# A change to a kernel

A Trainium2 kernel in raw Bass. Each change is traced through the code before it is run; then its result is given, and at the end why.

## The kernel

This version passes the check below. Parts that the changes do not touch are left out, as marked.

~~~python
from contextlib import ExitStack
from itertools import product as product_of
import concourse.bass as bass
from concourse import mybir
F32 = mybir.dt.float32
F32R = mybir.dt.float32r
I32 = mybir.dt.int32
ALU = mybir.AluOpType
ACT = mybir.ActivationFunctionType
AX = mybir.AxisListType.X
P = 128
EPS = 1e-5
# ... lines 13 to 18 left out
def now(eng, value):
    eng.compute_val(value)
    return value
def wait_first(eng, static, sem, value):
    value = now(eng, value)
    eng.wait_ge(*static)
    eng.wait_ge(sem, value)
class Events:
    def __init__(self, sem, names):
        self.sem, self.names, self.done = sem, names.split(), []
    def start(self, eng):
        eng.sem_inc(self.sem, 1)
# ... lines 31 to 34 left out
    def tick(self, name):
        assert self.names[len(self.done) % len(self.names)] == name, (self.names, self.done, name)
        self.done.append(name)
# ... lines 38 to 48 left out
        self.scored = sem(f"{name}_scored")
        self.maxed = sem(f"{name}_maxed")
        self.negated = sem(f"{name}_negated")
        self.parted = sem(f"{name}_parted")
        self.turned = sem(f"{name}_turned")
        self.rows = sem(f"{name}_rows")
        self.st = sem(f"{name}_st")
        self.exp = sem(f"{name}_exp")
        self.pv = sem(f"{name}_pv")
        self.os = sem(f"{name}_os")
def chain(*threads):
    for thread in threads:
        yield from thread
# ... lines 62 to 80 stand in the diff
        side = post(r - 2, last) if p else iter(())
        steps(side, LEAD_POST * p)
# ... lines 83 to 93 stand in the diff
    with fori(2, n - 1) as r:
        round_(r)
    round_(n - 1, ahead=False)
    round_(n, b=False, ahead=False, last=True)
    round_(n + 1, b=False, l=False, d=False, ahead=False, last=True)
def layers(nc, a, out, scratch, sem, ident, ones, cst, logits, bank):
    B, S, D = a["x"].shape
    NE, _, FD = a["L0_ffn_w1"].shape
    DC, FC = D // P, FD // P
    assert S == 2 * P and DC == 2 and FC == 8 and B % NE == 0
    x_d = a["x"].rearrange("b (t p) d -> b p t d", p=P)
    ctx_d = a["ctx_1024"].rearrange("b (t p) d -> b p t d", p=P)
# ... lines 106 to 109 left out
    with ExitStack() as stack:
        def sb(name, shape, dt=F32):
            return stack.enter_context(nc.sbuf_tensor(name, shape, dt))
        def tile(name, dt=F32):
            return sb(name, [P, 2, D], dt)
# ... lines 115 to 117 left out
        wr = sb("wr", [P, DC, NE])
        cols, b1T = sb("cols", [P, 24]), sb("b1T", [P, B, FC])
        rowA, rowbvC, rowu, rowbvD, rowboD, rowg2, rowb2 = (
            sb(n, [P, 1, D]) for n in ("rowA", "rowbvC", "rowu", "rowbvD", "rowboD", "rowg2", "rowb2"))
        qkbias = sb("qkbias", [P, 4])
        bqbk = sb("bqbk", [P, 1])
# ... lines 124 to 130 left out
        diag = sb("diag", [P, 2, P])
        bn, mv = sb("bn", [P, 2, 6]), sb("mv", [P, 2, 2])
        uw, rr = sb("uw", [P, 4]), sb("rr", [P, 4])
        st = sb("st", [P, 20])
        W1, W2, B2 = sb("W1", [P, DC, FD]), sb("W2", [P, FC, D]), sb("B2", [P, 1, D])
        HT = sb("HT", [P, FC, 2 * P])
        KS = HT[:, :, :].rearrange("p (c g) t -> p c g t", c=DC)
        KSs = HT
        QS = {8: sb("QS0", [P, 8, D], F32R), 16: sb("QS1", [P, 8, D], F32R)}
        KM = {8: sb("KM0", [P, 8, 4, D], F32R), 16: sb("KM1", [P, 8, 2, D], F32R)}
        MX, MH, MT = sb("MX", [P, 2, 2, 4]), sb("MH", [P, 2, 2, 4], F32R), sb("MT", [P, 2, 2, P])
        PT = sb("PT", [P, 8, 2, D])
        VA = {w: sb(f"VA{w}", [P, 2, D // w * (w + 1) + SLOT - w - 1]) for w in (8, 16)}
        OS = sb("OS", [P, 8, D])
        rh = sb("rh", [P, 4, 4, 4])
        raw = {n: PT[:, i, :, :] for i, n in enumerate(("WqA", "WkA", "WvA", "WoA", "WqC", "WkC"))}
        vecs, b1rows = OS[0:24, 0, 0:P], OS[:, 1, 0:P]
        PART_RESTS = {"k": (False, False, True), "q": (False, True, False)}
        def stacked(width, w, part, g):
            stack_ = KS if w == "k" else QS[width][:, :, :].rearrange("p (c g) t -> p c g t", c=DC)
# ... lines 151 to 154 left out
        NZERO = 16 * slots_d.shape[0]
# ... lines 156 to 167 left out
        s_x, s_cxA, s_cxC, s_w, s_store = (sem(n) for n in ("s_x", "s_cxA", "s_cxC", "s_w", "s_store"))
# ... lines 169 to 172 left out
        pe = {"A": Events(sem("pe_A"), "nT cxT qT s pT cT o"),
              "B1": Events(sem("pe_B1"), "nT k q v"), "HB": Events(sem("pe_HB"), "os0 os1 os2 os3"),
              "B2": Events(sem("pe_B2"), "aoT wo xfT f0 f1 f2 f3 y"),
# ... lines 176 to 178 left out
        dve = {"A": Events(sem("dve_A"), "bn mv uw n cxT max nb pT rs x"),
               "B1": Events(sem("dve_B1"), "bn mv uw y n kl ql v"), "HB": Events(sem("dve_HB"), "rh0 os0 rh1 os1 rh2 os2 rh3 os3"),
               "B2": Events(sem("dve_B2"), "aoT xf xfT x"),
# ... lines 182 to 184 left out
        pool = {"A": Events(sem("pool_A"), "r xb"), "B1": Events(sem("pool_B1"), "r"), "HB": Events(sem("pool_HB"), "x1 y"),
                "B2": Events(sem("pool_B2"), "xb"), "C": Events(sem("pool_C"), "r xb prT"), "D1": Events(sem("pool_D1"), "r yb"),
                "D2": Events(sem("pool_D2"), "r g h2 res")}
        act = {"A": Events(sem("act_A"), "nT qT exp cT"), "B1": Events(sem("act_B1"), "zT kh qh mask0 mask1"),
               "B2": Events(sem("act_B2"), "f0 f1 f2 f3"), "C": Events(sem("act_C"), "nT qT exp pn cT"),
# ... lines 190 to 198 left out
        loads += [(vecs[2 * i:2 * i + 2, :], a[n].rearrange("(c p) -> c p", p=P)) for i, n in enumerate(COLS)]
        loads += [(b1rows[r * NE * FC:(r + 1) * NE * FC, :], a["L0_ffn_b1"].rearrange("e (f p) -> (e f) p", p=P)) for r in range(B // NE)]
        loads += [(t[:, 0, :], a[n].partition_broadcast(P)) for t, n in (
# ... lines 202 to 207 left out
        def _(sp):
# ... lines 209 to 212 left out
            def load_w(b):
                e = now(sp, b % NE)
                sp.dma_start(W1[:, :, :], w1_d[e]).then_inc(s_w, 16)
                sp.dma_start(W2[:, :, :], w2_d[e]).then_inc(s_w, 16)
                sp.dma_start(B2[:, 0, :], a["L0_ffn_b2"][e].partition_broadcast(P)).then_inc(s_w, 16)
            def ready(table, part, rnd, name):
                value = now(sp, table[part].at(rnd, name))
# ... lines 220 to 228 left out
            for i in range(slots_d.shape[0]):
                sp.dma_start(slots_d[i], zeros[:, 0:4 * ROW]).then_inc(s_zero, 16)
            sp.wait_ge(s_zero, NZERO)
            sp.sem_inc(s_store, 16)
            def stacks(part, s, width, b):
                for w in "kq":
                    now(sp, b)
                    ready(act, part, b, w + "h")
                    for part_, rest in enumerate(PART_RESTS[w]):
                        for g in range(4) if not rest else ():
                            dst, src = stacked(width, w, part_, g)
                            sp.dma_start(dst, src).then_inc(s_stack[s, w], 16)
            def lin1(b):
                first = isinstance(b, int) and b == 0
                yield from idle(6)
                if not first:
                    ready(pe, "A", b, "cT")
                    load_cx(now(sp, b - 1), s_cxC)
# ... lines 247 to 257 left out
            def lin2(b, more):
                yield from idle(6)
                if not (isinstance(b, int) and b == B - 1):
                    nb = now(sp, b + 1)
                    ready(pe, "B2", b, "y")
                    ready(pool, "B2", b, "xb")
# ... lines 264 to 267 left out
                if more:
                    nb = now(sp, b + 2)
# ... lines 270 to 278 left out
            def post(b, last):
                yield from idle(2)
                ready(pool, "D2", b, "h2")
                sp.dma_start(tok_d[now(sp, b)], H2[:, :, :]).then_inc(s_store, 16)
                ready(pool, "D2", b, "res")
                sp.dma_start(res_d[now(sp, b)], RES[:, :, :]).then_inc(s_store, 16)
                yield
                yield from idle(2)
            schedule(sp.Fori, B, lin1, lin2, post, lambda b: idle(HEADS_B), lambda b: idle(HEADS_D), lambda b: None, lambda b: None)
            sp.wait_ge(s_store, 16 + B * 32)
        @block.gpsimd
        def _(g):
# ... lines 291 to 313 left out
            def lin1(b):
# ... lines 315 to 317 left out
                g.tensor_tensor(XB[:, :, :], X0[:, :, :], row(rowA), ALU.add).then_inc(*pool["A"].tick("xb"))
# ... lines 319 to 326 left out
            def heads_b(b):
                yield from idle(HEADS_B - 1)
                if not (isinstance(b, int) and b == 0):
                    ready(dve["B2"].sem, dve["B2"].at(b - 1, "x"))
                ready(dve["B1"].sem, dve["B1"].at(b, "n"))
                g.tensor_copy(X1c[:, :, :], X1[:, :, :]).then_inc(*pool["HB"].tick("x1"))
                g.tensor_copy(Yc[:, :, :], Y[:, :, :]).then_inc(*pool["HB"].tick("y"))
                yield
            def lin2(b, more):
                yield from idle(3)
                ready(s_w, b * 48 + 48)
                ready(pool["HB"].sem, pool["HB"].at(b, "x1"))
                ready(pool["D2"].sem, pool["D2"].before(b))
                g.tensor_tensor(XB[:, :, :], X1c[:, :, :], row(B2), ALU.add).then_inc(*pool["B2"].tick("xb"))
# ... lines 341 to 345 left out
                g.tensor_tensor(XB[:, :, :], X2[:, :, :], row(rowbvC), ALU.add).then_inc(*pool["C"].tick("xb"))
# ... lines 347 to 355 left out
                g.tensor_tensor(YB[:, :, :], YD[:, :, :], row(rowboD), ALU.add).then_inc(*pool["D1"].tick("yb"))
# ... lines 357 to 361 left out
            def post(b, last):
# ... lines 363 to 369 left out
                g.tensor_tensor(H2[:, :, :], XB[:, :, :], row(rowb2), ALU.add).then_inc(*pool["D2"].tick("h2"))
                g.tensor_tensor(RES[:, :, :], X3[:, :, :], XP[:, :, :], ALU.add).then_inc(*pool["D2"].tick("res"))
                yield
                yield from idle(2)
            schedule(g.Fori, B, lin1, lin2, post, heads_b, lambda b: idle(HEADS_D), lambda b: None, lambda b: None)
        @block.tensor
        def _(t):
            mm = t.matmul
# ... lines 378 to 384 left out
            def product(b, lhsT, rhs, m=2, last=True):
                for o in range(m):
                    for c in range(2):
                        i = mm(halves(b)[:, o, :], lhsT[:, c, o * P:(o + 1) * P], rhs[:, c, :], start=c == 0, stop=last and c == 1)
# ... lines 389 to 398 left out
            for o in range(2):
                for c in range(2):
                    mm(bank[0][:, NV + o:NV + 1 + o], raw["WkA"][:, c, o * P:(o + 1) * P], col("L0_xattn_bq", c), start=c == 0, stop=c == 1)
                for c in range(2):
                    i = mm(bank[0][:, NV + 2 + o:NV + 3 + o], cxT[:, c, o * P:(o + 1) * P], col("L1_xattn_bq", c), start=c == 0, stop=c == 1)
            i.then_inc(s_setpe, 1)
            for c in range(2):
                i = mm(bank[1][:, 0:1], col("L1_xattn_bq", c).broadcast_to([P, P]), col("L1_xattn_bk", c), start=c == 0, stop=c == 1)
            i.then_inc(s_setpe, 1)
            for c in range(2):
                i = mm(bank[2][:, 0:D], col("L0_xattn_bv", c).broadcast_to([P, P]), nT[:, c, :], start=c == 0, stop=c == 1)
            i.then_inc(s_setpe, 1)
            for c in range(2):
                i = mm(bank[3][:, 0:D], col("L1_xattn_bk", c).broadcast_to([P, P]), qT[:, c, :], start=c == 0, stop=c == 1)
# ... lines 413 to 416 left out
            def heads(part, before, s, h, b):
                V, K, Q, per = VA[h.width], KM[h.width], QS[h.width], h.width + 1
                base = {n: now(t, b * v) for n, v in dict(scored=h.slots * h.units, head=h.heads, slot=h.slots, group=h.groups).items()}
                for i, p in product_of(range(h.slots + 3), range(h.pairs)):
# ... lines 421 to 426 left out
                    if i < h.slots:
                        for u in range(2 * p, 2 * p + 2):
# ... lines 429 to 432 left out
                            mm(halves(n % 2), Q[0:MROW, i, r * P:(r + 1) * P], K[0:MROW, i, 2 * pair:2 * pair + 2, :], start=True, stop=True).then_inc(h.scored, 1)
# ... lines 434 to 440 left out
                    if 2 <= i <= h.slots + 1:
# ... lines 442 to 444 left out
                        for j in range(2 * p, 2 * p + 2):
                            n = slot * h.nh + j
                            if n >= 2:
                                t.wait_ge(h.exp, base["head"] + (n - 1))
                            for kc in range(2):
                                x = mm(halves(2 + n % 2)[:, kc, :], K[:, slot, j, kc * P:(kc + 1) * P], Q[:, slot, :], start=True, stop=True)
                            x.then_inc(h.st, 1)
                    if i >= 3 and p == h.pairs - 1 and (i - 2) * h.nh % 4 == 0:
                        grp = (i - 2) * h.nh // 4 - 1
                        t.wait_ge(h.exp, base["head"] + 4 * (grp + 1))
# ... lines 455 to 516 left out
            def lin2(b, more):
# ... lines 518 to 524 left out
                wait(t, dve, "B2", b, "aoT")
                product(7, AOT, wB["wo"]).then_inc(*E.tick("wo"))
                yield
                wait(t, dve, "B2", b, "xf")
                turn(6, XF).then_inc(*E.tick("xfT"))
                yield
                wait(t, dve, "B2", b, "xfT")
                t.wait_ge(s_w, b * 48 + 48)
                for k in range(4):
                    if k >= 2:
                        wait(t, act, "B2", b, f"f{k - 2}")
                    product(7 - k % 2, W1[:, :, 2 * k * P:], XFT).then_inc(*E.tick(f"f{k}"))
                    if k % 2:
                        yield
                wait(t, act, "B2", b, "f3")
# ... lines 540 to 611 left out
            schedule(t.Fori, B, lin1, lin2, post, lambda b: heads("HB", "B1", "B", h0, b), lambda b: heads("HD", "D1", "D", h1, b), lambda b: None, lambda b: None)
        @block.vector
        def _(v):
# ... lines 615 to 623 left out
            v.tensor_copy(b1T[:, :, :].rearrange("p b f -> p (b f)"), bank[1][:, 0:P]).then_inc(s_set, 1)
            for n, (dst, b) in enumerate(((nT, 2), (qT, 3), (cxT, 4))):
                v.wait_ge(s_setpe, 2 + n)
                v.tensor_copy(dst[:, :, :], halves(b)).then_inc(s_set, 1)
            for n, (dst, b) in enumerate(((MA, 5), (WA, 6), (MC, 7))):
# ... lines 629 to 635 left out
            v.tensor_tensor(rowA[:, 0, :], bank[2][:, 0:D], rowA[:, 0, :], ALU.add).then_inc(s_set, 1)
# ... lines 637 to 641 left out
            def moments(part, X, b):
# ... lines 643 to 651 left out
                v.tensor_scalar(uw[:, 0:2], mv[:, :, 1], EPS, None, ALU.add)
                v.tensor_scalar(uw[:, 2:4], mv[:, :, 1], 1.0 + EPS, EPS * EPS, ALU.mult, ALU.add).then_inc(*E.tick("uw"))
            def norm(dst, X, k):
                for r in range(2):
                    x = v.tensor_scalar(dst[:, r, :], X[:, r, :], mv[:, r, 0:1], rr[:, k + r:k + r + 1], ALU.subtract, ALU.mult)
                return x
            def take(part, bnk, dst, b, name):
                wait(v, pe, part, b, name)
                v.tensor_copy(dst[:, :, :], halves(bnk)).then_inc(*dve[part].tick(name))
            def rests(part, b, qbank, kbank, bias):
                for n, bnk, head, rest, name in (("k", kbank, KH, KL, "L1_ffn_bk"), ("q", qbank, QH, QL, "L1_ffn_bq")):
                    wait(v, act, part, b, n + "h")
                    if bias:
                        for c in range(2):
                            x = v.scalar_tensor_tensor(rest[:, c, :], halves(bnk)[:, c, :], col(name, c), head[:, c, :].bitcast(F32), ALU.add, ALU.subtract)
                    else:
                        x = v.tensor_tensor(rest, halves(bnk), head.bitcast(F32), ALU.subtract)
                    x.then_inc(*dve[part].tick(n + "l"))
            def values(part, b, w, bnk, bias):
                wait(v, pe, part, b, "v")
                for r in range(2):
                    dst = VA[w][:, r, 0:D // w * (w + 1)].rearrange("p (h d) -> p h d", d=w + 1)[:, :, 0:w]
                    src = halves(bnk)[:, r, :].rearrange("p (h d) -> p h d", d=w)
                    if bias:
                        x = v.tensor_tensor(dst, src, rowbvD[:, 0, :].rearrange("p (h d) -> p h d", d=w), ALU.add)
# ... lines 677 to 679 left out
            def heads(part, h, b):
                E, Q = dve[part], QS[h.width]
                base = {n: now(v, b * k) for n, k in dict(scored=h.slots * h.units, slot=h.slots).items()}
                for i, p in product_of(range(h.slots + 3), range(h.pairs)):
# ... lines 684 to 692 left out
                    if i < h.slots and p == h.pairs - 1:
# ... lines 694 to 699 left out
                        v.scalar_tensor_tensor(MT[:, i % 2, :, MROW + 4:MROW + 4 + h.nh], MX[:, i % 2, :, 0:h.nh], -1.0,
                                               MH[:, i % 2, :, 0:h.nh].bitcast(F32), ALU.mult, ALU.subtract).then_inc(h.parted, 1)
# ... lines 702 to 712 left out
            def lin1(b):
# ... lines 714 to 720 left out
                take("A", 7, cxT, b, "cxT")
# ... lines 722 to 728 left out
                take("A", 6, pT, b, "pT")
# ... lines 730 to 732 left out
                v.wait_ge(pool["HB"].sem, pool["HB"].before(b))
# ... lines 734 to 736 left out
                for r in range(2):
                    x = v.scalar_tensor_tensor(X1[:, r, :], halves(6)[:, r, :], st[:, 6 + r:7 + r], XB[:, r, :], ALU.mult, ALU.add)
# ... lines 739 to 752 left out
            def lin2(b, more):
                E = dve["B2"]
                take("B2", 6, AOT, b, "aoT")
                yield
                wait(v, pe, "B2", b, "wo")
                wait(v, pool, "HB", b, "y")
                v.wait_ge(pool["D2"].sem, pool["D2"].before(b))
                v.tensor_tensor(XF[:, :, :], halves(7), Yc[:, :, :], ALU.add).then_inc(*E.tick("xf"))
                yield
                take("B2", 6, XFT, b, "xfT")
                yield
                yield from idle(3)
                wait(v, pe, "B2", b, "y")
                wait(v, pool, "B2", b, "xb")
                v.tensor_tensor(X2[:, :, :], halves(7), XB[:, :, :], ALU.add).then_inc(*E.tick("x"))
                wait(v, dve, "B2", b, "x")
# ... lines 769 to 774 left out
                take("C", 7, cxT, b, "cxT")
                yield
                wait(v, dve, "C", b, "n")
                for r in range(2):
                    x = v.tensor_tensor_reduce(out=PR[:, r, :], in0=N[:, r, :], in1=rowu[:, 0, :], scale=1.0, scalar=0.0,
                                               op0=ALU.mult, op1=ALU.add, accum_out=st[:, 10 + r:11 + r])
                x.then_inc(*E.tick("c0"))
                wait(v, dve, "C", b, "c0")
                v.tensor_scalar(st[:, 10:12], st[:, 10:12], bqbk[:, 0:1], None, ALU.add).then_inc(*E.tick("c"))
# ... lines 784 to 789 left out
                v.tensor_tensor(st[:, 12:14], st[:, 12:14], st[:, 10:12], ALU.add).then_inc(*E.tick("mxc"))
                wait(v, dve, "C", b, "mxc")
                v.tensor_tensor(st[:, 2:4], st[:, 10:12], st[:, 12:14], ALU.subtract).then_inc(*E.tick("nb"))
                yield
                wait(v, act, "C", b, "pn")
                v.tensor_tensor(st[:, 14:16], st[:, 4:6], st[:, 8:10], ALU.add).then_inc(*E.tick("z"))
# ... lines 796 to 800 left out
                take("C", 7, pT, b, "pT")
# ... lines 802 to 806 left out
                for r in range(2):
                    x = v.scalar_tensor_tensor(X3[:, r, :], halves(7)[:, r, :], st[:, 6 + r:7 + r], XB[:, r, :], ALU.mult, ALU.add)
# ... lines 809 to 822 left out
            def post(b, last):
                E = dve["D2"]
                take("D2", 6, AOTD, b, "aoT")
# ... lines 826 to 828 left out
                v.tensor_tensor(XP[:, :, :], halves(7), YB[:, :, :], ALU.add).then_inc(*E.tick("xp"))
# ... lines 830 to 836 left out
                for c in range(2):
                    x = v.tensor_scalar(H2T[:, c, :], halves(6)[:, c, :], col("L1_ffn_ln2_g", c), col("L1_ffn_ln2_b", c), ALU.mult, ALU.add)
# ... lines 839 to 841 left out
                v.tensor_copy(logits[:, bass.ts(b, 2), :], bank[7][:, 0:2 * NE].rearrange("p (t e) -> p t e", t=2)).then_inc(*E.tick("lg"))
                yield
            schedule(v.Fori, B, lin1, lin2, post, lambda b: heads("HB", h0, b), lambda b: heads("HD", h1, b), lambda b: None, lambda b: None)
        @block.scalar
        def _(s_):
            s_.wait_ge(s_set, NSET)
            for events in act.values():
                events.start(s_)
            def take(part, bnk, dst, b, name, tick=None):
                wait(s_, pe, part, b, name)
                s_.activation(dst[:, :, :], halves(bnk), ACT.Copy).then_inc(*act[part].tick(tick or name))
            def take_cols(part, bnk, dst, b, name, tick, scale=None, bias=None):
                wait(s_, pe, part, b, name)
                for c in range(2):
                    kw = {} if scale is None else {"scale": col(scale, c)}
                    x = s_.activation(dst[:, c, :], halves(bnk)[:, c, :], ACT.Identity, bias=bias(c), **kw)
                x.then_inc(*act[part].tick(tick))
            def masks(part, s, w, b):
                s_.wait_ge(s_stack[s, "k"], b * STACKED + STACKED)
                s_.wait_ge(s_rests[s, "k"], b * RESTED + RESTED)
                for half in range(2):
                    for j in range(SLOT // w):
                        x = s_.activation(KM[w][0:MROW, 4 * half:4 * half + 4, j, :], KSs[0:MROW, 4 * half:4 * half + 4, :], ACT.Copy,
                                          scale=cst[0:MROW, C_MASK[w] + j:C_MASK[w] + j + 1])
                    x.then_inc(*act[part].tick(f"mask{half}"))
            def heads(n_steps, h, b):
                base = {n: now(s_, b * k) for n, k in dict(head=h.heads, group=h.groups).items()}
                def outputs(grp):
                    s_.wait_ge(h.pv, base["group"] + (grp + 1))
                    s_.activation(OS[:, grp, :], bank[4][:, 0:D], ACT.Copy).then_inc(h.os, 1)
                for i, p in product_of(range(h.slots + 3), range(h.pairs)):
                    for j in range(2 * p, 2 * p + 2) if 2 <= i <= h.slots + 1 else ():
                        n = (i - 2) * h.nh + j
                        s_.wait_ge(h.st, base["head"] + (n + 1))
                        if n >= 8:
                            s_.wait_ge(h.pv, base["group"] + (n // 4 - 1))
                        s_.activation(PT[:, n % 8, :, :], halves(2 + n % 2), ACT.Exp, scale=h.scale).then_inc(h.exp, 1)
# ... lines 879 to 882 left out
            def lin1(b):
                yield from idle(2)
                take("A", 6, nT, b, "nT")
                yield
                take_cols("A", 6, qT, b, "qT", "qT", bias=lambda c: qkbias[:, c:c + 1])
                yield
                wait(s_, dve, "A", b, "nb")
                for r in range(2):
                    x = s_.activation(PR[:, r, :], halves(7)[:, r, :], ACT.Exp, bias=st[:, 2 + r:3 + r], scale=float(D) ** -0.5, accum_out=st[:, 4 + r:5 + r])
# ... lines 892 to 894 left out
                take("A", 7, cT, b, "cT")
# ... lines 896 to 899 left out
                take("B1", 7, KH, b, "k", "kh")
                take("B1", 6, QH, b, "q", "qh")
                yield
                yield
            def lin2(b, more):
                yield from idle(3)
                for k in range(4):
                    for f in (2 * k, 2 * k + 1):
                        if f % 2 == 0:
                            wait_first(s_, (s_set, NSET), pe["B2"].sem, pe["B2"].at(b, f"f{k}"))
                        x = s_.activation(HT[:, f, :], halves(7 - k % 2)[:, f % 2, :], ACT.Gelu, bias=b1T[:, bass.ts(b, 1), f])
                    x.then_inc(*act["B2"].tick(f"f{k}"))
# ... lines 912 to 914 left out
                take("C", 6, nT, b, "nT")
                yield
                take_cols("C", 6, qT, b, "qT", "qT", bias=lambda c: qkbias[:, 2 + c:3 + c])
                yield
                wait(s_, dve, "C", b, "nb")
                for r in range(2):
                    x = s_.activation(PR[:, r, :], halves(6)[:, r, :], ACT.Exp, bias=st[:, 2 + r:3 + r], accum_out=st[:, 4 + r:5 + r])
                x.then_inc(*act["C"].tick("exp"))
                for r in range(2):
                    x = s_.activation(st[:, 8 + r:9 + r], bank[7][:, r:r + 1], ACT.Exp, bias=st[:, 2 + r:3 + r])
# ... lines 925 to 927 left out
                take("C", 6, cT, b, "cT")
# ... lines 929 to 932 left out
                take_cols("D1", 6, KH, b, "k", "kh", bias=lambda c: col("L1_ffn_bk", c))
                take_cols("D1", 7, QH, b, "q", "qh", bias=lambda c: col("L1_ffn_bq", c))
                yield
                yield
            schedule(s_.Fori, B, lin1, lin2, lambda b, last: idle(POST), lambda b: heads(HEADS_B, h0, b), lambda b: heads(HEADS_D, h1, b),
                     lambda b: masks("B1", "B", 8, b), lambda b: masks("D1", "D", 16, b))
def experts(nc, a, out, scratch, sem, ident, ones, cst, logits, bank):
    B, S, D = a["x"].shape
    T = B * S
    NE, _, FD = a["L1_ffn_w1"].shape
    NT, DC, FC = T // P, D // P, FD // P
    CAP = -(-T // 4)
    GAIN = 1.0 - 0.2
    HALF = 512
    HT4 = HALF // P
    NH = CAP // HALF
# ... lines 949 to 952 left out
    slots_d = scratch["slots"].rearrange("(e h r p) d -> (e h) p r d", h=NH, r=HT4, p=P)
    with ExitStack() as stack:
        def sb(name, shape, dt=F32):
            return stack.enter_context(nc.sbuf_tensor(name, shape, dt))
        def table(name):
            return sb(name, [P, NT, NE])
        pr, eq, key, m1, m2, l2, cum, tot, run, loc1, loc2, keep = (
            table(n) for n in ("pr", "eq", "key", "m1", "m2", "l2", "cum", "tot", "run", "loc1", "loc2", "keep"))
        mx, zs, kx, kx1, t1, t2, den, f1, f2, g1, g2, w = (
            sb(n, [P, NT]) for n in ("mx", "zs", "kx", "kx1", "t1", "t2", "den", "f1", "f2", "g1", "g2", "wv"))
        put1, put2 = (sb(n, [P, NT], I32) for n in ("put1", "put2"))
        pay = sb("pay", [P, NT, ROW - D])
        RING = 8
# ... lines 966 to 976 stand in the diff
        gate = [sb(f"gate{i}", [P, HT4]) for i in range(2)]
        s_ld, s_tk, s_pay = sem("s_ld"), [sem(f"s_tk{i}") for i in range(RING)], sem("s_pay")
        s_d, s_ex, s_cum, s_bt = sem("s_d"), sem("s_ex"), sem("s_cum"), sem("s_bt")
# ... lines 980 to 995 stand in the diff
                if n >= RING:
                    sp.wait_ge(s_sc[n % RING], 32 * (n // RING))
                sp.dma_start(tk[:, n % RING, 0:D], tok_d[n]).then_inc(s_tk[n % RING], 16)
            for i in range(RING):
# ... lines 1000 to 1020 stand in the diff
        def _(g):
            g.dma_start(out[T:T + P, :], cst[:, 0:D]).then_inc(s_add, 16)
            g.wait_ge(s_routed, 1)
            for n in range(NT):
                g.wait_ge(s_tk[n % RING], 16 * (n // RING + 1))
                g.wait_ge(s_pay, n + 1)
                for put in (put1, put2):
                    g.indirect_dma_start(out=scratch["slots"], out_offset=bass.IndirectOffsetOnAxis(ap=put[:, n:n + 1], axis=0),
                                         in_=tk[:, n % RING, :], in_offset=None,
                                         bounds_check=NE * CAP - 1, oob_is_err=False).then_inc(s_sc[n % RING], 16)
            g.sem_inc(s_added, 1)
            with g.Fori(0, NE // 2) as k:
                for j in range(4):
                    for r in range(HT4):
                        n = (k * 4 + j) * HT4 + r
                        before = now(g, n * 16 + 16)
                        wait_first(g, (s_routed, 1), s_yv, 1 + (n + 1))
                        g.wait_ge(s_add, before)
                        if r == 0:
                            g.sem_inc(s_added, 1)
                        g.indirect_dma_start(out=out, out_offset=bass.IndirectOffsetOnAxis(ap=rows_[j % 2][:, r:r + 1], axis=0),
                                             in_=yo[j % 2][:, r, :], in_offset=None,
                                             bounds_check=T + P - 1, oob_is_err=True, compute_op=ALU.add).then_inc(s_add, 16)
# ... lines 1044 to 1050 stand in the diff
                t.wait_ge(s_ex, 1 + i)
                mm(bank[2 * i][:, 0:NT * NE], cst[:, C_TRI:C_TRI + P], flat(m), start=True, stop=True)
                mm(bank[2 * i + 1][:, 0:NT * NE], ones, flat(m), start=True, stop=True).then_inc(s_cum, 1)
            t.wait_ge(s_routed, 1)
            t.sem_inc(s_xt, 1)
            t.sem_inc(s_y, 1)
            def turn(i):
                for c in range(DC):
                    for r in range(HT4):
                        x = t.transpose(bank[c][:, r * P:(r + 1) * P], xg[i][:, r, c * P:(c + 1) * P], ident)
                x.then_inc(s_xt, 1)
            t.wait_ge(s_xg[0], 16)
            turn(0)
            with t.Fori(0, NE // 2) as k:
# ... lines 1065 to 1106 stand in the diff
            def link(ins):
                count[0] += 1
                ins.then_inc(s_d, 1)
                v.wait_ge(s_d, count[0])
            def each(x):
                return x[:, :].unsqueeze(2).broadcast_to([P, NT, NE])
            def const(c):
                return cst[:, c:c + NE].unsqueeze(1).broadcast_to([P, NT, NE])
            A = lambda x: x[:, :, :]
            tt, sc = v.tensor_tensor, v.tensor_scalar
            link(v.tensor_reduce(mx[:, :], A(logits), AX, ALU.max))
            link(tt(A(pr), A(logits), each(mx), ALU.subtract))
# ... lines 1119 to 1126 left out
            link(v.scalar_tensor_tensor(A(l2), A(m1), -3.0e38, A(logits), ALU.mult, ALU.add))
# ... lines 1128 to 1131 left out
            link(v.tensor_reduce(zs[:, :], A(pr), AX, ALU.add))
# ... lines 1133 to 1135 left out
            v.tensor_copy(b1T[:, :, :].rearrange("p e f -> p (e f)"), bank[7][:, 0:NE * FC])
            def places(i, m, loc, first_total):
                v.wait_ge(s_cum, i + 1)
                view = lambda b: bank[b][:, 0:NT * NE].rearrange("p (n e) -> p n e", e=NE)
                link(v.tensor_copy(A(tot), view(2 * i + 1)))
                link(sc(A(loc), view(2 * i), -1.0, None, ALU.add))
                link(v.tensor_copy(A(run), A(tot)))
                src, dst, step = run, cum, 1
                while step < NT:
                    v.tensor_copy(dst[:, 0:step, :], src[:, 0:step, :])
                    link(tt(dst[:, step:NT, :], src[:, step:NT, :], src[:, 0:NT - step, :], ALU.add))
                    src, dst, step = dst, src, 2 * step
                link(tt(loc[:, 1:NT, :], loc[:, 1:NT, :], src[:, 0:NT - 1, :], ALU.add))
                if first_total is not None:
                    link(tt(A(loc), A(loc), first_total[:, :, :].broadcast_to([P, NT, NE]), ALU.add))
                return src
            def use(m, loc, t_, g_, f_, put):
                link(v.scalar_tensor_tensor(A(keep), A(loc), float(CAP), A(m), ALU.is_lt, ALU.mult))
                link(v.tensor_reduce(g_[:, :], A(keep), AX, ALU.add))
                link(tt(A(key), A(keep), A(pr), ALU.mult))
                link(v.tensor_reduce(t_[:, :], A(key), AX, ALU.add))
                link(sc(A(key), A(loc), float(CAP - 1), None, ALU.min))
                link(tt(A(key), A(key), const(C_BASE), ALU.add))
                link(tt(A(key), A(key), A(m), ALU.mult))
                link(v.tensor_reduce(f_[:, :], A(key), AX, ALU.add))
                link(sc(w[:, :], g_[:, :], -float(NE * CAP), float(NE * CAP), ALU.mult, ALU.add))
                link(tt(w[:, :], w[:, :], f_[:, :], ALU.add))
                link(v.tensor_copy(put[:, :], w[:, :]))
            src = places(0, m1, loc1, None)
            total1 = sb("total1", [P, 1, NE])
            link(v.tensor_copy(total1[:, :, :], src[:, NT - 1:NT, :]))
            places(1, m2, loc2, total1)
            use(m1, loc1, t1, g1, f1, put1)
            use(m2, loc2, t2, g2, f2, put2)
            v.tensor_copy(w[:, 0:1], kx[:, 0:1]).then_inc(s_routed, 1)
            link(tt(den[:, :], t1[:, :], t2[:, :], ALU.add))
            link(sc(den[:, :], den[:, :], 1.1920929e-07, None, ALU.max))
            link(v.reciprocal(den[:, :], den[:, :]))
# ... lines 1174 to 1179 stand in the diff
            link(v.tensor_copy(pay[:, :, 3], g2[:, :]))
            for n in range(NT):
                if n >= RING:
                    v.wait_ge(s_sc[n % RING], 32 * (n // RING))
# ... lines 1184 to 1194 stand in the diff
                    v.wait_ge(s_xg[b], (k * 2 + (j // 2 + 1)) * 16)
                    v.wait_ge(s_added, u + 1)
                    v.scalar_tensor_tensor(where[b][:, :], xg[b][:, :, D], 0.0, cst[:, C_PAST:C_PAST + HT4], ALU.is_equal, ALU.mult)
                    v.tensor_scalar(gate[b][:, :], xg[b][:, :, D + 1], cst[:, bass.ds(C_FIRST + e, 1)], None, ALU.is_equal)
                    v.tensor_tensor(xg[b][:, :, D + 2], xg[b][:, :, D + 2], xg[b][:, :, D + 3], ALU.subtract).then_inc(s_meta, 1)
                    v.wait_ge(s_meta, u * 3 + 1)
                    v.scalar_tensor_tensor(rows_[b][:, :], xg[b][:, :, D], -1.0, where[b][:, :], ALU.add, ALU.add)
# ... lines 1202 to 1212 stand in the diff
    B, S, D = a["x"].shape
    T, NE = B * S, a["L1_ffn_w1"].shape[0]
    CAP = -(-T // 4)
    scratch = {n: nc.dram_tensor(f"{n}_dram", shape, F32, kind="Internal").ap()
               for n, shape in (("tokens", (T, D)), ("slots", (NE * CAP, ROW)))}
    with ExitStack() as stack:
        def sem(name):
            return stack.enter_context(nc.semaphore(name))
        cst_t = stack.enter_context(nc.sbuf_tensor("cst", [P, C_ALL], F32))
        ones_t = stack.enter_context(nc.sbuf_tensor("ones", [P, P], F32))
        logits = stack.enter_context(nc.sbuf_tensor("logits", [P, T // P, NE], F32))
        bank = [stack.enter_context(nc.psum_tensor(f"bank{i}", [P, 512], F32)) for i in range(8)]
# ... lines 1225 to 1228 left out
def constants(NE, CAP, T):
# ... lines 1230 to 1238 left out
    c[:, C_FIRST:C_FIRST + NE] = NE - np.arange(NE)
    c[:, C_BASE:C_BASE + NE] = CAP * np.arange(NE)
# ... lines 1241 to 1245 left out
def kernel(**inputs):
# ... lines 1247 to 1253 left out
    B, S, D = named["x"].shape
    named["constants"] = constants(named["L1_ffn_w1"].shape[0], -(-B * S // 4), B * S)
    for name, v in named.items():
        arrays[f"in_{name}_dram"] = v
        args[name] = nc.dram_tensor(f"in_{name}_dram", v.shape, _mybir.dt.from_np(v.dtype), kind="ExternalInput").ap()
# ... lines 1259 to 1262 left out
~~~

## The check

Each version is built for the chip and then run in the instruction-level simulator with its race detector on. The run must end, and the outputs must be finite and agree with the reference within bounds. A version can fail by a data race, a semaphore race, a deadlock, NaN or inf, wrong values, a read of memory that it has not written, or a refusal by the build. The simulator fills memory that was never written with NaN and refuses most reads of bytes that still belong to an earlier tile.

## Change 1, to the kernel above

~~~diff
--- before.py
+++ after.py
@@ -62,19 +62,19 @@
 def steps(thread, n):
     for _ in range(n):
         next(thread)
-def weave(main, side, n_main, n_side, tail):
-    done = 0
+def weave(main, side, n_main, n_side, beside):
     for i in range(n_main):
         next(main)
-        while done < n_side and done * (n_main - tail) < (i + 1) * n_side:
-            next(side)
-            done += 1
-    steps(side, n_side - done)
+        n = min(beside[i], n_side)
+        steps(side, n)
+        n_side -= n
+    steps(side, n_side)
 def idle(n):
     return iter([0] * n)
 LIN1, LIN2, POST, HEADS_B, HEADS_D = 12, 18, 5, 26, 13
 LEAD_POST, LEAD_LIN1, AHEAD = 2, 2, 2
-TAIL_B, TAIL_D = 5, 3
+BESIDE_B = [2, 1, 1, 1, 1, 1, 1, 1, 1, 1, 2, 1, 1, 1, 1, 1, 1, 1, 1, 1, 1, 0, 0, 0, 0, 0]
+BESIDE_D = [1, 1, 1, 1, 0, 1, 1, 1, 1, 0, 0, 0, 0]
 def schedule(fori, n, lin1, lin2, post, heads_b, heads_d, masks_b, masks_d):
     def round_(r, b=True, p=True, l=True, d=True, ahead=True, last=False):
         nxt = lin1(r + 1) if ahead else iter(())
@@ -83,11 +83,11 @@
         if b:
             masks_b(r)
         side = chain(side, lin2(r - 1, ahead) if l else iter(()), (next(nxt) for _ in range(AHEAD * ahead)))
-        weave(heads_b(r) if b else iter(()), side, HEADS_B * b, (POST - LEAD_POST) * p + LIN2 * l + AHEAD * ahead, TAIL_B)
+        weave(heads_b(r) if b else iter(()), side, HEADS_B * b, (POST - LEAD_POST) * p + LIN2 * l + AHEAD * ahead, BESIDE_B)
         steps(nxt, LEAD_LIN1 * ahead)
         if d:
             masks_d(r - 1)
-        weave(heads_d(r - 1) if d else iter(()), nxt, HEADS_D * d, (LIN1 - AHEAD - LEAD_LIN1) * ahead, TAIL_D)
+        weave(heads_d(r - 1) if d else iter(()), nxt, HEADS_D * d, (LIN1 - AHEAD - LEAD_LIN1) * ahead, BESIDE_D)
     round_(-1, b=False, p=False, l=False, d=False)
     round_(0, p=False, l=False, d=False)
     round_(1, p=False)
@@ -966,11 +966,14 @@
         tk = sb("tk", [P, RING, ROW])
         W1 = [sb(f"W1_{i}", [P, DC, FD]) for i in range(2)]
         W2 = [sb(f"W2_{i}", [P, FC, D]) for i in range(2)]
-        B2 = [sb(f"B2_{i}", [P, 1, D]) for i in range(2)]
+        B2 = sb("B2_all", [P, NE, D])
+        W1S = [[sb(f"W1{x}{i}", [P, DC, FD], F32R) for x in "hl"] for i in range(2)]
+        W2S = [[sb(f"W2{x}{i}", [P, FC, D], F32R) for x in "hl"] for i in range(2)]
         b1rows, b1T = sb("b1rows2", [NE * FC, P]), sb("b1T2", [P, NE, FC])
         xg = [sb(f"xg{i}", [P, HT4, ROW]) for i in range(2)]
-        xgT = [sb(f"xgT{i}", [P, DC, HALF]) for i in range(2)]
-        hT = sb("hT", [P, FC, HALF])
+        xgT = [[sb(f"xgT{x}{i}", [P, DC, HALF], F32R) for x in "hl"] for i in range(2)]
+        hT = [sb(f"hT{x}", [P, FC, HALF], F32R) for x in "hl"]
+        hid = sb("hid", [P, 2, HALF])
         yo = [sb(f"yo{i}", [P, HT4, D]) for i in range(2)]
         where = [sb(f"where{i}", [P, HT4]) for i in range(2)]
         rows_ = [sb(f"rows{i}", [P, HT4], I32) for i in range(2)]
@@ -980,16 +983,27 @@
         s_routed, s_sc = sem("s_routed"), [sem(f"s_sc{i}") for i in range(RING)]
         s_w = [sem(f"s_w{i}") for i in range(2)]
         s_xg = [sem(f"s_xg{i}") for i in range(2)]
-        s_xt, s_xv, s_h, s_hr, s_y, s_yv = (sem(n) for n in ("s_xt", "s_xv", "s_h", "s_hr", "s_y", "s_yv"))
+        s_xt, s_xh, s_xl, s_h, s_hh, s_hid, s_hl, s_y, s_yv = (
+            sem(n) for n in ("s_xt", "s_xh", "s_xl", "s_h", "s_hh", "s_hid", "s_hl", "s_y", "s_yv"))
+        s_wh, s_wl = ([sem(f"{n}{i}") for i in range(2)] for n in ("s_wh", "s_wl"))
         s_meta, s_yb, s_add, s_added, s_a1 = sem("s_meta"), sem("s_yb"), sem("s_add"), sem("s_added"), sem("s_a1")
         block = stack.enter_context(nc.Block())
+        HB = (2, 3, 6, 7)
+        PIECES = 4
+        TERMS = ((0, 0), (0, 1), (1, 0))
+        def pieces(i):
+            for W, parts in ((W1[i], W1S[i]), (W2[i], W2S[i])):
+                n = W.shape[1] // 2
+                for k in range(2):
+                    yield [x[:, k * n:(k + 1) * n, :] for x in (W, *parts)]
         def load_weights(sp, i, e):
             sp.dma_start(W1[i][:, :, :], w1_d[e]).then_inc(s_w[i], 16)
             sp.dma_start(W2[i][:, :, :], w2_d[e]).then_inc(s_w[i], 16)
-            sp.dma_start(B2[i][:, 0, :], a["L1_ffn_b2"][e].partition_broadcast(P)).then_inc(s_w[i], 16)
         @block.sync
         def _(sp):
             sp.dma_start(b1rows[:, :], a["L1_ffn_b1"].rearrange("e (f p) -> (e f) p", p=P)).then_inc(s_ld, 16)
+            for e in range(NE):
+                sp.dma_start(B2[:, e, :], a["L1_ffn_b2"][e].partition_broadcast(P)).then_inc(s_ld, 16)
             load_weights(sp, 0, 0)
             load_weights(sp, 1, 1)
             for n in range(NT):
@@ -1000,21 +1014,26 @@
                 sp.wait_ge(s_sc[i], 32 * (NT // RING))
             for i in range(2):
                 sp.dma_start(xg[i][:, :, :], slots_d[i]).then_inc(s_xg[i], 16)
+            sp.wait_ge(s_wh[0], PIECES)
+            sp.wait_ge(s_wl[0], PIECES)
+            load_weights(sp, 0, 2)
             with sp.Fori(0, NE // 2) as k:
                 ahead = [now(sp, (k * 4 + j + 2) % (NE * NH)) for j in range(4)]
                 turned = [now(sp, 1 + (k * 4 + (j + 1))) for j in range(4)]
                 known = [now(sp, (k * 4 + (j + 1)) * 3) for j in range(4)]
-                done = [now(sp, 1 + (k * 4 + (j + 1)) * HT4) for j in range(4)]
-                nxt = [now(sp, (k * 2 + 2 + i) % NE) for i in range(2)]
+                split = [now(sp, (k + 1) * PIECES), now(sp, (k + 2) * PIECES)]
+                nxt = [now(sp, (k * 2 + 3 + i) % NE) for i in range(2)]
                 for j in range(4):
                     sp.wait_ge(s_xt, turned[j])
                     sp.wait_ge(s_meta, known[j])
                     sp.dma_start(xg[j % 2][:, :, :], slots_d[ahead[j]]).then_inc(s_xg[j % 2], 16)
-                    if j % 2 == 1:
-                        sp.wait_ge(s_yb, done[j])
-                        load_weights(sp, j // 2, nxt[j // 2])
+                    if j % 2 == 0:
+                        i = 1 - j // 2
+                        sp.wait_ge(s_wh[i], split[j // 2])
+                        sp.wait_ge(s_wl[i], split[j // 2])
+                        load_weights(sp, i, nxt[j // 2])
             for i in range(2):
-                sp.wait_ge(s_w[i], 48 * (NE // 2 + 1))
+                sp.wait_ge(s_w[i], 32 * (NE // 2 + 2 - i))
                 sp.wait_ge(s_xg[i], 16 * (NE + 1))
             sp.wait_ge(s_add, 16 + 16 * NE * NH * HT4)
         @block.gpsimd
@@ -1044,7 +1063,7 @@
         @block.tensor
         def _(t):
             mm = t.matmul
-            t.wait_ge(s_ld, 16)
+            t.wait_ge(s_ld, 16 * (NE + 1))
             t.transpose(bank[7][:, 0:NE * FC], b1rows[:, :], ident[0:NE * FC, 0:NE * FC]).then_inc(s_bt, 1)
             flat = lambda x: x[:, :, :].rearrange("p n e -> p (n e)")
             for i, m in enumerate((m1, m2)):
@@ -1065,42 +1084,63 @@
                 for j in range(4):
                     u = k * 4 + j
                     i = j // 2
-                    t.wait_ge(s_xv, u * DC + DC)
-                    t.wait_ge(s_w[i], k * 48 + 48)
+                    t.wait_ge(s_xh, u * DC + DC)
+                    t.wait_ge(s_xl, u * DC + DC)
+                    t.wait_ge(s_wh[i], k * PIECES + PIECES)
+                    t.wait_ge(s_wl[i], k * PIECES + PIECES)
                     for f in range(FC):
-                        b = 2 + f % 2
-                        if f >= 2:
-                            t.wait_ge(s_hr, 1 + u * FC + (f - 1))
-                        else:
-                            t.wait_ge(s_hr, 1 + u * FC)
-                        for c in range(DC):
-                            x = mm(bank[b][:, :], W1[i][:, c, f * P:(f + 1) * P], xgT[j % 2][:, c, :], start=c == 0, stop=c == DC - 1)
+                        t.wait_ge(s_hh, u * FC + (f + 1))
+                        t.wait_ge(s_hid, u * FC + (f + 1))
+                        for n, (p, q) in enumerate(TERMS):
+                            for c in range(DC):
+                                x = mm(bank[HB[f % 4]][:, :], W1S[i][p][:, c, f * P:(f + 1) * P], xgT[j % 2][q][:, c, :],
+                                       start=(n, c) == (0, 0), stop=(n, c) == (len(TERMS) - 1, DC - 1))
                         x.then_inc(s_h, 1)
                     t.wait_ge(s_xg[(j + 1) % 2], (k * 2 + ((j + 1) // 2 + 1)) * 16)
                     turn((j + 1) % 2)
-                    t.wait_ge(s_hr, 1 + u * FC + FC)
+                    t.wait_ge(s_hh, u * FC + (FC + 4))
+                    t.wait_ge(s_hl, u * FC + FC)
                     for r in range(HT4):
                         if r >= 2:
                             t.wait_ge(s_yb, 1 + u * HT4 + (r - 1))
                         else:
                             t.wait_ge(s_yb, 1 + u * HT4)
-                        for f in range(FC):
-                            x = mm(bank[4 + r % 2][:, 0:D], hT[:, f, r * P:(r + 1) * P], W2[i][:, f, :], start=f == 0, stop=f == FC - 1)
+                        for n, (p, q) in enumerate(TERMS):
+                            for f in range(FC):
+                                x = mm(bank[4 + r % 2][:, 0:D], hT[p][:, f, r * P:(r + 1) * P], W2S[i][q][:, f, :],
+                                       start=(n, f) == (0, 0), stop=(n, f) == (len(TERMS) - 1, FC - 1))
                         x.then_inc(s_y, 1)
         @block.scalar
         def _(s_):
             s_.wait_ge(s_d, 2)
             s_.activation(pr[:, :, :], pr[:, :, :], ACT.Exp).then_inc(s_a1, 1)
-            s_.sem_inc(s_hr, 1)
+            s_.sem_inc(s_hh, 4)
+            def split(i, piece):
+                W, head, rest = piece
+                s_.activation(head, W, ACT.Copy).then_inc(s_wh[i], 1)
+            def take(i):
+                for c in range(DC):
+                    s_.activation(xgT[i][0][:, c, :], bank[c][:, :], ACT.Copy).then_inc(s_xh, 1)
+            s_.wait_ge(s_w[0], 32)
+            for piece in pieces(0):
+                split(0, piece)
+            s_.wait_ge(s_xt, 2)
+            take(0)
             with s_.Fori(0, NE // 2) as k:
                 for j in range(4):
-                    u = k * 4 + j
+                    u, e, other = k * 4 + j, k * 2 + j // 2, 1 - j // 2
+                    piece = pieces(other)
                     for f in range(FC):
                         if f == 0:
                             s_.wait_ge(s_y, 1 + u * HT4)
-                        e = k * 2 + j // 2
                         wait_first(s_, (s_bt, 1), s_h, u * FC + (f + 1))
-                        s_.activation(hT[:, f, :], bank[2 + f % 2][:, :], ACT.Relu, bias=b1T[:, bass.ds(e, 1), f]).then_inc(s_hr, 1)
+                        s_.activation(hT[0][:, f, :], bank[HB[f % 4]][:, :], ACT.Relu, bias=b1T[:, bass.ds(e, 1), f]).then_inc(s_hh, 1)
+                        if j % 2 == 0 and f % 2:
+                            if f == 1:
+                                s_.wait_ge(s_w[other], (k + (1 if other else 2)) * 32)
+                            split(other, next(piece))
+                    s_.wait_ge(s_xt, u + 3)
+                    take((j + 1) % 2)
         @block.vector
         def _(v):
             count = [0]
@@ -1174,6 +1214,12 @@
             for t_, g_ in ((t1, g1), (t2, g2)):
                 link(tt(t_[:, :], t_[:, :], den[:, :], ALU.mult))
                 link(v.scalar_tensor_tensor(g_[:, :], t_[:, :], GAIN, g_[:, :], ALU.mult, ALU.mult))
+            def split(i, piece, done):
+                W, head, rest = piece
+                v.wait_ge(s_wh[i], done)
+                v.tensor_tensor(rest, W, head.bitcast(F32), ALU.subtract).then_inc(s_wl[i], 1)
+            for n, piece in enumerate(pieces(0)):
+                split(0, piece, n + 1)
             v.tensor_copy(pay[:, :, 0], cst[:, C_ID:C_ID + NT])
             v.tensor_copy(pay[:, :, 1], kx1[:, :])
             v.tensor_copy(pay[:, :, 2], g1[:, :])
@@ -1184,11 +1230,12 @@
                 v.tensor_copy(tk[:, n % RING, D:ROW], pay[:, n, :]).then_inc(s_pay, 1)
             v.sem_inc(s_yv, 1)
             v.sem_inc(s_yb, 1)
-            def take(i):
+            v.sem_inc(s_hid, 4)
+            def take(i, first):
                 for c in range(DC):
-                    v.tensor_copy(xgT[i][:, c, :], bank[c][:, :]).then_inc(s_xv, 1)
-            v.wait_ge(s_xt, 2)
-            take(0)
+                    v.wait_ge(s_xh, first + (c + 1))
+                    v.tensor_tensor(xgT[i][1][:, c, :], bank[c][:, :], xgT[i][0][:, c, :].bitcast(F32), ALU.subtract).then_inc(s_xl, 1)
+            take(0, 0)
             with v.Fori(0, NE // 2) as k:
                 for j in range(4):
                     u, b, e = k * 4 + j, j % 2, k * 2 + j // 2
@@ -1202,11 +1249,24 @@
                     v.tensor_tensor(gate[b][:, :], gate[b][:, :], xg[b][:, :, D + 2], ALU.mult).then_inc(s_meta, 1)
                     v.wait_ge(s_meta, u * 3 + 2)
                     v.tensor_tensor(gate[b][:, :], gate[b][:, :], xg[b][:, :, D + 3], ALU.add).then_inc(s_meta, 1)
-                    v.wait_ge(s_xt, u + 3)
-                    take((j + 1) % 2)
+                    other, piece = 1 - j // 2, pieces(1 - j // 2)
+                    for f in range(FC + 1):
+                        if f < FC:
+                            v.wait_ge(s_h, u * FC + (f + 1))
+                            if f >= 2:
+                                v.wait_ge(s_hl, u * FC + (f - 1))
+                            v.tensor_scalar(hid[:, f % 2, :], bank[HB[f % 4]][:, :], b1T[:, bass.ds(e, 1), f], 0.0, ALU.add, ALU.max).then_inc(s_hid, 1)
+                        if f:
+                            v.wait_ge(s_hid, u * FC + (f + 4))
+                            v.wait_ge(s_hh, u * FC + (f + 4))
+                            v.tensor_tensor(hT[1][:, f - 1, :], hid[:, (f - 1) % 2, :], hT[0][:, f - 1, :].bitcast(F32), ALU.subtract).then_inc(s_hl, 1)
+                        if j % 2 == 0 and f % 2:
+                            split(other, next(piece), (k + (0 if other else 1)) * PIECES + ((f + 1) // 2))
+                    v.wait_ge(s_hl, u * FC + FC)
+                    take((j + 1) % 2, u * DC + DC)
                     for r in range(HT4):
                         v.wait_ge(s_y, 1 + u * HT4 + (r + 1))
-                        v.tensor_tensor(yo[b][:, r, :], bank[4 + r % 2][:, 0:D], B2[j // 2][:, 0, :], ALU.add).then_inc(s_yb, 1)
+                        v.tensor_tensor(yo[b][:, r, :], bank[4 + r % 2][:, 0:D], B2[:, bass.ds(e, 1), :].squeeze(1), ALU.add).then_inc(s_yb, 1)
                         v.wait_ge(s_yb, 1 + u * HT4 + (r + 1))
                         v.tensor_scalar(yo[b][:, r, :], yo[b][:, r, :], gate[b][:, r:r + 1], None, ALU.mult).then_inc(s_yv, 1)
 def program(nc, a, out):
~~~

### Trace

1. The hunks in order.
 - `weave` takes a list `beside`; `BESIDE_B`/`BESIDE_D` replace the tails.
 - Expert buffers: `B2_all`, splits `W1S`/`W2S`, `xgT` and `hT` as F32R pairs, `hid`.
 - Semaphores `s_xh s_xl s_hh s_hid s_hl s_wh s_wl` replace `s_xv s_hr`; `HB = (2, 3, 6, 7)`, `pieces`; a weight load is now 32.
 - SP: B2 loads on `s_ld`, an early reload of buffer 0, a new reload rule and final waits.
 - PE: three-term products, four hidden banks.
 - ACT: weight heads, `xgT` heads, `hT` heads.
 - DVE: the rests, `hid`, and a dynamic B2 index.

2. Weave. `BESIDE_B` has 1+9+1+10+5 = 26 entries, sum 23 = (5-2)+18+2. `BESIDE_D` has 13, sum 8 = 12-2-2. The old rule gave ceil((i+1)*23/21) cumulative steps: 2 at i=0, 11 at i=9, 13 at i=10, 23 at i=20, which is the new list. For D, ceil(0.8*(i+1)) gives 1,2,3,4,4,5,6,7,8, also the same. Full rounds are therefore unchanged. Round 0 has n_side 2: both steps now come at i=0, where the old rule put them at i=0 and i=10. `min` and the closing `steps` keep the total. Every engine uses the same list. The bodies of those `lin1` steps are partly left out; nothing printed ties them to a later head step.

3. Space. `b1T` copied from `bank[1][:, 0:P]` gives B*8 = 128, so B=16, T=4096, NT=32, CAP=1024. NE is not printed; 8 is taken. Bytes per partition: W1 and W2 32768, splits 65536, B2 8192, xgT 16384, hT 32768, hid 4096, yo 8192, tables 12288. The sum is 180224. With ROW near 260, `xg` and `tk` add about 16640, and the small tables, `ones` and `logits` about 5000. That is near 202 KB against the Trainium skill's roughly 208 KiB (212992 bytes) on its SBUF page. `C_ALL` is not printed, but constants of a few KiB fit.

4. Operand rules. ACT `Copy` and `Relu` write the F32R heads, and DVE subtracts `head.bitcast(F32)`, one PSUM input at most. Matmul operands `W1S[i][p]` and `xgT[..][q]` are both F32R, with output [128,512] fp32, exactly one bank. The `layers` code builds F32R heads and rests for its products too. `b1T[:, bass.ds(e, 1), f]` as a DVE scalar is [P,1] fp32, like `cst[:, bass.ds(C_FIRST + e, 1)]`. `B2[:, bass.ds(e, 1), :].squeeze(1)` is [P,256], matching `yo[b][:, r, :]`.

5. First weights. SP loads experts 0 and 1. ACT waits `s_w[0]` 32 and makes 4 heads; DVE makes 4 rests behind `s_wh`. SP then waits 4 and 4 and loads expert 2 into raw buffer 0. Could SP stall routing? That wait stands after all token loads, and DVE's initial split needs only ACT's early heads, so it closes.

6. Weight trips. At k=0, j=0, `other` is 1: ACT waits `s_w[1]` 32 and splits expert 1 at f=1,3,5,7; DVE waits `s_wh[1]` 1..4. SP waits split[0]=4 and loads expert 3. At j=2, `other` is 0: ACT waits 64 (expert 2), DVE waits 5..8, and SP waits 8 and loads expert 4. PE at k=1 wants `s_wh[0]` 8, reached. At k=3, j=2, ACT waits 160: buffer 0 has had loads 0, 2, 4, 6 and the wrapped 0, five in all. The final waits are 192 for six loads and 160 for five, as counted.
 Can a split overwrite weights in use? `W1S[1]` was last read by the y products of the preceding j=3, and ACT waits `s_y` at `1 + u * HT4` when f is 0. DVE's rest follows `s_wh`, so it is ordered too.
 Can raw weights be overwritten early? SP waits both `s_wh[i]` and `s_wl[i]`, which cover both readers.

7. Hidden ring. `s_hh` and `s_hid` start at 4. At u=0, f=0 PE wants 1, already there; at f=4 it wants 5, meaning f=0 has been read by both ACT and DVE from bank 2. At u=1, f=0 it wants 9, which is f=4 of u=0, again bank 2. After the last f, PE waits `s_hh` u*8+12 and `s_hl` u*8+8, all heads and rests. DVE's `hid` wait at f=1 is 5 (one done), and at f=8 it is 12. Slot f%2 is rewritten at f after `s_hl` f-1, so rest f-2 is finished. The counts close. Bank 7 held the b1 transpose; DVE's copy to `b1T` precedes `s_routed`, which PE waits on before its loop.

8. Do ACT and DVE meet in one hidden bank? ACT waits `s_h` f+1 and reads `bank[HB[f % 4]]`; DVE waits the same value and reads the same bank for `hid`. Nothing orders the two reads. The Trainium skill's PSUM page reports that ScalarE and VectorE reads of one bank and quadrant collide on silicon. No bytes change in either read, so this is no ordinary read/write race; whether the check treats two reads as a bank conflict is not settled by these lines. PE's next write to the bank is ordered after both. The point stays open as the main risk.

9. Transposed tiles. `turn(0)` brings `s_xt` to 2; ACT's take gives `s_xh` 1,2 and DVE's gives `s_xl` 1,2 after each head, so here the two engines are ordered per bank. In the loop `turn` brings u+3, ACT waits u+3, and DVE waits u*2+2+c+1. PE's next turn rewrites banks 0 and 1 only after both reach (u+1)*2+2. `xgT` buffer (j+1)%2 was last read by unit u-1, whose `s_h` is passed.

10. Deadlock. At u=0 PE needs the next `xg`, loaded before the loop. SP's block at j=0 needs only ACT and DVE through f=7 of u=0, which depend on PE's hidden products and on expert 1, already requested. The later xg reload needs `s_xt` u+2, reached one unit earlier. DVE's `s_hl` precedes `take`, PE needs no take before its y products, and ACT's take needs `s_xt`, incremented before those products. No cycle forms.

11. B2 and values. PE waits `s_ld` 16*(NE+1), all nine transfers, and DVE reads B2 only after `s_y`. The three terms drop only low-times-low. The y group starts at (0,0) and stops at (2,7) in its own bank, with `s_yb` guarding reuse. `hid` repeats relu(x+bias) with ADD then MAX, so the rest matches the head.

12. Weighing. Counts, reuse and operands close. The riskiest access is the rewrite of a hidden bank with two readers, closed by `t.wait_ge(s_hid, u * FC + (f + 1))` beside the `s_hh` wait. The remaining doubt is the simultaneous reads of step 8, which would be reported as a bank conflict if the detector counts reads. The forecast is a pass, with that as the likeliest failure.

Verdict before the run: it passes the check (chance of passing: 62 in 100).

### Result

The version failed with a data race.

~~~text
PsumBankConflict: PSUM bank conflict (core 0): Activation READ(bank2) and the earlier DVE READ(bank2) both use PSUM bank 2, partitions 0-31, and nothing orders them: the earlier instruction is DVE instruction #3534 and engine Activation is only synchronized with DVE instructions through #3527.
Prior Instruction I-8948 : DVE TensorScalarPtr out=[dt.float32@hid_set:[[1024, 128], [1, 512]]] in=[dt.float32@bank2_set:[[512, 128], [1, 512]], dt.float32@b1T2_set:R[DVE_tmp_8953][[64, 128], [8, 1]], 0] op0=AluOpType.add reverse0=False op1=AluOpType.max reverse1=False apply_transpose=False is_tensor_scalar_addr=False is_scalar_tensor_tensor=False is_tensor_tensor_scan=False negate_second_output=False  update:S[s_hid]++1
Current Instruction I-8368 : ACT Activation out=[dt.float32r@hTh_set:[[4096, 128], [1, 512]]] in=[dt.float32@bank2_set:[[512, 128], [1, 512]], dt.float32@b1T2_set:R[Activation_tmp_8366][[64, 128], [8, 1]], 1, 0] func=ActivationFunctionType.Relu  update:S[s_hh]++1
~~~

## Trying a fix

Step 8 found this: the earlier DVE #3534 is the `hid` read of bank 2, the current Activation the `Relu` read, synchronized with DVE only through #3527. DVE's read must wait for ACT's head f, count `u * FC + (f + 5)` of `s_hh`, which itself follows `s_h`.

~~~diff
--- before.py
+++ after.py
@@ -1253,5 +1253,5 @@
                     for f in range(FC + 1):
                         if f < FC:
-                            v.wait_ge(s_h, u * FC + (f + 1))
+                            v.wait_ge(s_hh, u * FC + (f + 5))
                             if f >= 2:
                                 v.wait_ge(s_hl, u * FC + (f - 1))
~~~

`s_hh` starts at 4, so head f of unit u brings it to u*8+f+5. DVE then reads each hidden bank after ACT, and through ACT after PE; ACT's next read of that bank follows a PE write that waits for `s_hid`. ACT's heads wait for no `hid` of their own f, so no cycle appears. `take` is already ordered. What remains is a hidden fault later in the expert loop, or the space estimate. Chance of passing: 85 in 100.

The patched version passed the check.

The run confirms that ordering the two readers is enough for the check; the patched version was not run on a chip. The patch cures the fault and keeps both readers, giving up the overlap of their reads of one bank. "DVE's read must wait" is too strong: ACT waiting for DVE's read would order them too. The later `v.wait_ge(s_hh, u * FC + (f + 4))` is now redundant and could go. The space estimate was no longer open at the try: the first run had already built the same buffers and reached the expert loop.

## Why change 1 failed

The rule is that of the Trainium skill's PSUM page: two engines may not use one PSUM bank and quadrant at once, reads against reads included. In the expert loop before change 1 the hidden banks were 2 and 3, and ACT alone read them.

A chip would be harmed whenever the reads overlap, which nothing in the failed version prevents: that page measured `PSUM_COLLISION`, status 1004 and mostly wrong data.

The trace in hindsight. Step 8 found the exact pair, then left it open: "no ordinary read/write race; whether the check treats two reads as a bank conflict is not settled". Step 12 then forecast a pass. The skill page that step 8 itself cites counts reads against reads, so the pair had to be taken as a fault. Step 9 had the contrast at hand, since in `take` DVE waits `s_xh` after ACT's read; the patched version gives the hidden banks that same order. Step 12's closing line, the `s_hid` wait beside `s_hh`, orders only PE's rewrite after the two readers, not the readers against each other.

Step 2 is incomplete: besides round 0, rounds 1 (20 side steps) and n-1 (21) also change pace. Its arithmetic for full rounds holds. Step 6 names the wrong buffer: the y products read `W2S[1]`, and the hidden products before them read `W1S[1]`; the `s_y` wait follows both, so its conclusion stands. The byte sum of 180224 recounts, and the stride 64 of `b1T2` in the message agrees with NE=8.

To carry over. When a change lets a second engine use a PSUM bank and quadrant, if only to read, look for waits that order the two engines' accesses with each other; between two readers, a shared wait on the producer, or a later wait by the writer on both, does not do so.
